# A change to a kernel

A Trainium2 kernel in Tile. Each change is traced through the code before it is run; then its result is given, and at the end why.

## The inputs

From the reference program:

~~~python
kernel_name = 'mk_cond_resid_d1_seqx_r4_d36b50'
def setup_inputs(seed: int=0):
    np.random.seed(seed)
    _w = jnp.asarray
    def _rec_inputs():
        import jax
        import jax.numpy as jnp
        _rk = jax.random.key(seed)
        x = -0.0005207 + 1.001 * jax.random.normal(jax.random.fold_in(_rk, 1), (8, 512, 256), jnp.float32)
        _lenS = 512 - jax.random.randint(jax.random.fold_in(_rk, 7), (8,), 0, max(1, 512 // 4) + 1, jnp.int32)
        _lenS2 = 512 - jax.random.randint(jax.random.fold_in(_rk, 8), (8,), 0, max(1, 512 // 4) + 1, jnp.int32)
        fside_Bx8_0 = jax.random.uniform(jax.random.fold_in(_rk, 11), (8, 8), jnp.float32, 0.0, 0.556406)
        condB_sharedgateprob = jax.random.uniform(jax.random.fold_in(_rk, 12), (8,), jnp.float32, 0.0, 0.794948)
        return (x, fside_Bx8_0, condB_sharedgateprob)
    x, fside_Bx8_0, condB_sharedgateprob = _rec_inputs()
    def _L0_cond_setup():
        import jax, jax.numpy as jnp
        import numpy as np
        E, B, S, D, F = (8, 2, 256, 256, 1024)
        key = jax.random.key(seed)
        ks = jax.random.split(key, 9)
        sc_d = 1.0 / np.sqrt(D)
        sc_f = 1.0 / np.sqrt(F)
        hidden_states = jax.random.normal(ks[0], (B, S, D), dtype=jnp.float32)
        gating_probs = jax.nn.softmax(jax.random.normal(ks[1], (B, E), dtype=jnp.float32), axis=-1)
        shared_gate_prob = jax.nn.sigmoid(jax.random.normal(ks[2], (B, 1), dtype=jnp.float32))
        Wg = jax.random.normal(ks[3], (E, D, F), dtype=jnp.float32) * sc_d
        Wu = jax.random.normal(ks[4], (E, D, F), dtype=jnp.float32) * sc_d
        Wd = jax.random.normal(ks[5], (E, F, D), dtype=jnp.float32) * sc_f
        Sg = jax.random.normal(ks[6], (D, F), dtype=jnp.float32) * sc_d
        Su = jax.random.normal(ks[7], (D, F), dtype=jnp.float32) * sc_d
        Sd = jax.random.normal(ks[8], (F, D), dtype=jnp.float32) * sc_f
        return {'hidden_states': hidden_states, 'gating_probs': gating_probs, 'shared_gate_prob': shared_gate_prob, 'Wg': Wg, 'Wu': Wu, 'Wd': Wd, 'Sg': Sg, 'Su': Su, 'Sd': Sd}
    _L0_cond_all = _L0_cond_setup()
    _L0_cond_in = {k: v for k, v in _L0_cond_all.items() if k in ('Wg', 'Wu', 'Wd', 'Sg', 'Su', 'Sd')}
    del _L0_cond_all
    return {'x': x, 'fside_Bx8_0': fside_Bx8_0, 'condB_sharedgateprob': condB_sharedgateprob, 'L0_cond_Wg': _L0_cond_in['Wg'], 'L0_cond_Wu': _L0_cond_in['Wu'], 'L0_cond_Wd': _L0_cond_in['Wd'], 'L0_cond_Sg': _L0_cond_in['Sg'], 'L0_cond_Su': _L0_cond_in['Su'], 'L0_cond_Sd': _L0_cond_in['Sd']}
~~~

## The kernel

This version passes the check below.

~~~python
from contextlib import ExitStack
from functools import partial
import concourse.bass as bass
import concourse.tile as tile
from concourse import mybir
from concourse.bass import ts
from concourse.masks import make_identity
from concourse._compat import with_exitstack
F32 = mybir.dt.float32
AF = mybir.ActivationFunctionType
ALU = mybir.AluOpType
PSUM = bass.MemoryType.PSUM
@with_exitstack
def kernel_body(
    ctx: ExitStack,
    tc: tile.TileContext,
    x: bass.AP,
    gates: bass.AP,
    shared_gate: bass.AP,
    Wg: bass.AP,
    Wu: bass.AP,
    Wd: bass.AP,
    Sg: bass.AP,
    Su: bass.AP,
    Sd: bass.AP,
    out: bass.AP,
):
    nc = tc.nc
    B, S, D = x.shape
    E, _, F = Wg.shape
    P = 128
    NT = S // P
    NE = E + 1
    NI = 4
    GRP = F // (NI * P)
    NH = B // NI
    CI = (0.0, 1.0, -1.0, 2.0)
    PAIRS = ((1, 0), (0, 2), (3, 0), (1, 2), (3, 1), (3, 2))
    OWN = (0, 1, 2, 3)
    SWAPPED = 5
    const = ctx.enter_context(tc.tile_pool(name="const", bufs=1))
    wpool = ctx.enter_context(tc.tile_pool(name="w", bufs=5))
    atpool = ctx.enter_context(tc.tile_pool(name="at", bufs=3))
    upool = ctx.enter_context(tc.tile_pool(name="u", bufs=3))
    xpool = ctx.enter_context(tc.tile_pool(name="xp", bufs=4))
    vpool = ctx.enter_context(tc.tile_pool(name="v", bufs=3))
    bpool = ctx.enter_context(tc.tile_pool(name="b", bufs=2))
    ppool = ctx.enter_context(tc.tile_pool(name="p", bufs=6))
    ddpool = ctx.enter_context(tc.tile_pool(name="dd", bufs=8))
    hpool = ctx.enter_context(tc.tile_pool(name="h", bufs=11))
    sumpool = ctx.enter_context(tc.tile_pool(name="sum", bufs=8))
    tpool = ctx.enter_context(tc.tile_pool(name="t", bufs=2))
    apool = ctx.enter_context(tc.tile_pool(name="ap", bufs=1))
    zpool = ctx.enter_context(tc.tile_pool(name="z", bufs=6))
    spool = ctx.enter_context(tc.tile_pool(name="s", bufs=4))
    dpool = ctx.enter_context(tc.tile_pool(name="d", bufs=2))
    iopool = ctx.enter_context(tc.tile_pool(name="io", bufs=2))
    dram = ctx.enter_context(
        tc.tile_pool(name="dram", bufs=1, space=bass.MemoryType.DRAM)
    )
    ps_g = ctx.enter_context(tc.tile_pool(name="ps_g", bufs=3, space=PSUM))
    ps_o = ctx.enter_context(tc.tile_pool(name="ps_o", bufs=1, space=PSUM))
    ident = const.tile([P, P], F32, name="ident")
    make_identity(nc, ident)
    gp = nc.gpsimd
    ve = nc.vector
    def weights(e):
        return (Wg[e], Wu[e], Wd[e]) if e < E else (Sg, Su, Sd)
    coef = const.tile([P, NE, B], F32, name="coef")
    gt = const.tile([P, B, E], F32, name="gt")
    sgt = const.tile([P, B], F32, name="sgt")
    def load_gates():
        nc.scalar.dma_start(
            gt.rearrange("p b e -> p (b e)"),
            gates.rearrange("b e -> (b e)").partition_broadcast(P),
        )
        nc.scalar.dma_start(sgt, shared_gate.partition_broadcast(P))
    def make_coef():
        rest = const.tile([P, B], F32, name="rest")
        gp.tensor_scalar(rest, sgt, -1.0, 1.0, ALU.mult, ALU.add)
        for e in range(E):
            gp.tensor_tensor(coef[:, e, :], gt[:, :, e], rest, ALU.mult)
        gp.tensor_copy(coef[:, E, :], sgt)
    def issue_after(later, *first):
        for at in first:
            tc.add_manual_dep(
                later.ins,
                at.ins.name,
                mybir.DependencyInfo(
                    mybir.DependencyClass.NoSync, mybir.DependencyReason.DATA
                ),
                reason="issue order",
            )
    scratch = {}
    backs = {}
    outgoing = []
    carry_on = {}
    xhub = {}
    xdram = {}
    recent = {}
    latest_h = []
    turned = [False, False]
    po_next = [0]
    held = [False, False]
    def new_po(name, turns=False):
        k = po_next[0]
        if held[k]:
            k = 1 - k
        if not turns:
            po_next[0] = 1 - k
        return ps_o.tile([P, S], F32, tag=f"po{k}", name=name), k
    def load_rows(pool, tag, b):
        rows = []
        for c in range(2):
            if pool is not xpool:
                t = pool.tile([P, 2, D], F32, tag=tag, name=f"xin{b}_{c}")
            elif c == 0:
                both = pool.tile([P, NT, D], F32, tag=tag, name=f"xin{b}")
            if pool is xpool:
                t = both[:, 2 * c : 2 * c + 2]
            nc.sync.dma_start(
                t, x[b].rearrange("(p t) d -> p t d", t=NT)[:, 2 * c : 2 * c + 2, :]
            )
            rows.append(t)
        return rows
    def squares(a, b, q):
        return a[b].rearrange("s (k q d) -> q s k d", k=2, d=32)[q]
    def load_turned(to, b):
        at = x[b].rearrange("(c r t) d -> r t c d", r=32, t=NT)
        for k in (1, 0):
            for q in range(4):
                nc.sync.dma_start(
                    to[k][ts(q, 32)].rearrange("r (t c d) -> r t c d", t=NT, d=32),
                    at[:, :, :, ts(4 * k + q, 32)],
                )
    def first_products(u, rows):
        xt = xhub[0, 0] = xpool.tile([P, 2, S], F32, tag="x", name="x0_0")
        banks = []
        for k in range(2):
            pt, n = new_po(f"ptx0_0_{k}")
            turned[n] = True
            banks.append(pt)
        for m in range(2):
            u.bank[0, 0, m] = new_bank(u, m, "c00")
        def half(t, c):
            return t.rearrange("d (l t h) -> d l t h", l=4, h=32)[:, :, 2 * c : 2 * c + 2]
        def bring(c, k):
            at = banks[k].rearrange("d (l t h) -> d t h l", l=4, h=32)
            for t in range(2):
                nc.tensor.transpose(at[:, 2 * c + t], rows[c][:, t, ts(k, P)], ident)
            (nc.scalar.copy if k else ve.tensor_copy)(half(xt[:, k], c), half(banks[k], c))
        def product(c, m):
            nc.tensor.matmul(
                half(u.bank[0, 0, m], c), u.raw[0][:, m, 0], half(xt[:, 0], c),
                start=c == 0, stop=True, skip_group_check=True,
            )
        bring(0, 0)
        bring(0, 1)
        product(0, 0)
        bring(1, 0)
        product(0, 1)
        bring(1, 1)
        product(1, 0)
        product(1, 1)
    def turn_x(h, rows):
        for i in range(1, NI):
            xt = xpool.tile([P, 2, S], F32, tag="x", name=f"x{h}_{i}")
            for n_, k in enumerate((1, 0)):
                pt, n = new_po(f"ptx{h}_{i}_{k}")
                at = pt.rearrange("d (l t h) -> d t h l", l=4, h=32)
                for t in range(NT):
                    nc.tensor.transpose(at[:, t], rows[i][t // 2][:, t % 2, ts(k, P)], ident)
                turned[n] = True
                if k == 1:
                    nc.scalar.copy(xt[:, 1], pt)
                else:
                    made = ve.scalar_tensor_tensor(
                        xt[:, 0], xt[:, 1], -CI[i], pt, ALU.mult, ALU.add
                    )
                    first_order(units[0], made, "x", i)
                if n_ == 1:
                    xhub[h, i] = xt
                yield
    def prepare(h):
        def tile_of(name):
            return iopool.tile([P, 2, S], F32, tag="io", name=f"{name}{h}")
        for i in range(NI):
            to = xdram[h, i] = dram.tile([P, 2, S], F32, tag=f"xd{h}_{i}", name=f"xd{h}_{i}")
            rows = [
                zpool.tile([P, S], F32, tag="z", name=f"xin{i}_{k}_{h}") for k in range(2)
            ]
            load_turned(rows, NI * h + i)
            yield
            yield
            both = tile_of(f"xt{i}_")
            for k in (1, 0):
                ve.transpose(both[:, k], rows[k])
                if k == 0 and CI[i] != 0.0:
                    ve.scalar_tensor_tensor(
                        both[:, 0], both[:, 1], -CI[i], both[:, 0], ALU.mult, ALU.add
                    )
                yield
            yield
            for k in (1, 0):
                nc.sync.dma_start(to[:, k], both[:, k])
            yield
        for p, (i, j) in enumerate(PAIRS):
            d = CI[i] - CI[j]
            to = dram.tile([P, 3, S], F32, tag=f"xs{h}_{p}", name=f"xs{h}_{p}")
            at = {}
            for n in (i, j):
                at[n] = tile_of(f"f{p}_{n}_")
                issue_after(nc.sync.dma_start(at[n], xdram[h, n]), *recent.values())
            yield
            yield
            v, B_i, B_j = at[i][:, 0], at[i][:, 1], at[j][:, 1]
            gp.tensor_tensor(v, v, at[j][:, 0], ALU.subtract)
            if d != 1.0:
                gp.tensor_scalar(v, v, 1.0 / d, 0.0, ALU.mult, ALU.add)
            yield
            gp.tensor_tensor(B_j, v, B_j, ALU.add)
            yield
            gp.tensor_tensor(B_i, v, B_i, ALU.add)
            yield
            yield
            yield
            for k, made in enumerate((v, B_j, B_i)):
                nc.sync.dma_start(to[:, k], made)
            scratch[h, p] = to
            yield
    def load_x(h, i):
        xhub[h, i] = xpool.tile([P, 2, S], F32, tag="x", name=f"x{h}_{i}")
        nc.sync.dma_start(xhub[h, i], xdram[h, i])
    BEHIND = {
        ("b", 3): ("h", 2, 0),
        ("b", 0): ("x", 2), ("v", 1): ("P", 2), ("h", 2): ("P", 3), ("v", 2): ("other", 0, 1),
        ("b", 1): ("add", 0, 0), ("other", 1, 0): ("add", 0, 0), ("h", 3): ("v", 2), ("v", 3): ("X", 0), ("v", 4): ("X", 1), ("v", 5): ("add", 3, 0),
    }
    def first_order(u, made, *what):
        if u.n == 0:
            u.issued[what] = made
            for late, early in BEHIND.items():
                if what in (late, early) and late in u.issued and early in u.issued:
                    issue_after(u.issued[late], u.issued[early])
    def scale_difference(u):
        while u.unscaled:
            v, s = u.unscaled.pop(0)
            nc.scalar.mul(v, v, s)
    def x_difference(u, p):
        i, j = PAIRS[p]
        v = vpool.tile([P, S], F32, tag="v", name=f"v{u.name}_{p}")
        if (u.h, p) not in scratch:
            d = CI[i] - CI[j]
            made = ve.tensor_sub(v, xhub[u.h, i][:, 0], xhub[u.h, j][:, 0])
            first_order(u, made, "v", p)
            if d != 1.0:
                u.unscaled.append((v, 1.0 / d))
                if p < 3:
                    scale_difference(u)
        else:
            recent["v"] = nc.sync.dma_start(v, scratch[u.h, p][:, 0])
        u.V[p] = v
    def x_sums(u, p):
        i, j = PAIRS[p]
        v = u.V[p]
        b = bpool.tile([P, 2, S], F32, tag="b", name=f"b{u.name}_{p}")
        if (u.h, p) not in scratch:
            first_order(u, ve.tensor_add(b[:, 0], v, xhub[u.h, j][:, 1]), "b", p)
            gp.tensor_tensor(b[:, 1], v, xhub[u.h, i][:, 1], ALU.add)
            scratch[u.h, p] = dram.tile(
                [P, 3, S], F32, tag=f"xs{u.h}_{p}", name=f"xs{u.h}_{p}"
            )
            u.store.append((scratch[u.h, p], v, b))
        else:
            recent["b"] = nc.sync.dma_start(b, scratch[u.h, p][:, 1:3])
        u.VB[p] = b
    def store_forms(u):
        for to, v, b in u.store:
            nc.sync.dma_start(to[:, 0], v)
            nc.sync.dma_start(to[:, 1:3], b)
        u.store = []
    def touch_banks():
        banks = [
            pool.tile([P, S], F32, tag=tag, name=f"touch{tag}{k}")
            for pool, tag, n in ((ps_g, "g0", 3), (ps_g, "g1", 3), (ps_o, "po0", 1), (ps_o, "po1", 1))
            for k in range(n)
        ][:-1]
        zero = zpool.tile([P, 2 * S], mybir.dt.bfloat16, tag="z", name="zero")[:, :P]
        ve.memset(zero, 0.0)
        warm = const.tile([P, 1], F32, name="warm")
        nc.scalar.activation(warm, ident[:, 0:1], AF.Silu)
        for bank in banks:
            nc.tensor.matmul(
                bank.rearrange("p (n f) -> p n f", f=P), zero,
                zero.unsqueeze(1).to_broadcast([P, S // P, P]), start=True, stop=True,
            )
    class Unit:
        pass
    units = []
    for h in range(NH):
        for e in range(NE):
            for g in range(GRP):
                u = Unit()
                u.n, u.h, u.e, u.g = len(units), h, e, g
                u.opens = e == 0 and g == 0
                u.closes = e == NE - 1 and g == GRP - 1
                u.name = f"{h}_{e}_{g}"
                u.raw, u.at, u.U, u.W, u.V, u.VB = {}, {}, {}, {}, {}, {}
                u.Ps, u.Ds, u.f, u.bank, u.h_ = {}, {}, {}, {}, {}
                u.sg, u.rows, u.cols, u.X, u.store = {}, {}, {}, {}, []
                u.sums, u.puts, u.unscaled = [], (), []
                u.ad, u.Ud, u.Wd = {}, {}, {}
                u.issued = {}
                units.append(u)
    def load_w(u, i, queue=nc.sync):
        if i not in u.raw:
            u.raw[i] = wpool.tile([P, 2, 2, P], F32, tag="w", name=f"w{u.name}_{i}")
        t = u.raw[i]
        for m in range(2):
            queue.dma_start(
                t[:, m],
                weights(u.e)[m][:, ts(NI * u.g + i, P)].rearrange(
                    "(k p) f -> p k f", p=P
                ),
            )
    def make_at(u, i):
        raw = u.raw[i]
        if CI[i] == 0.0:
            u.at[i] = raw[:, :, 1]
            return
        t = atpool.tile([P, 2, P], F32, tag="at", name=f"at{u.name}_{i}")
        at_of(t, CI[i], raw[:, :, 0], raw[:, :, 1])
        u.at[i] = t
    def at_of(t, c, a, A):
        if c == -1.0:
            gp.tensor_tensor(t, A, a, ALU.subtract)
        else:
            gp.tensor_tensor(t, a, A, ALU.add)
            if c == 2.0:
                gp.tensor_tensor(t, t, a, ALU.add)
    def w_difference(u, p):
        i, j = PAIRS[p]
        U = upool.tile([P, 2, P], F32, tag="u", name=f"u{u.name}_{p}")
        gp.tensor_tensor(U, u.at[i], u.at[j], ALU.subtract)
        u.U[p] = U
    def w_sums(u, p):
        i, j = PAIRS[p]
        d = CI[i] - CI[j]
        W = bpool.tile([P, 2, 2, P], F32, tag="wb", name=f"wb{u.name}_{p}")
        a = [u.raw[k][:, :, 0] for k in (i, j)]
        if d != 1.0:
            for r in range(2):
                nc.scalar.mul(W[:, r], a[r], d)
                a[r] = W[:, r]
        gp.tensor_tensor(W[:, 0], u.U[p], a[0], ALU.subtract)
        gp.tensor_tensor(W[:, 1], a[1], u.U[p], ALU.subtract)
        u.W[p] = W
    def load_d(u):
        t = dpool.tile([P, NI, D], F32, tag="wd", name=f"wd{u.name}")
        r0 = NI * u.g * P
        nc.sync.dma_start(
            t, weights(u.e)[2][r0 : r0 + NI * P].rearrange("(c p) d -> p c d", p=P)
        )
        u.raw_d = t
    def make_ad(u):
        a, A = u.raw_d[:, :, 0:P], u.raw_d[:, :, P : 2 * P]
        t = dpool.tile([P, NI - 1, P], F32, tag="ad", name=f"ad{u.name}")
        for i in range(NI):
            u.ad[i] = A[:, i]
            if CI[i] != 0.0:
                u.ad[i] = t[:, i - 1]
                at_of(u.ad[i], CI[i], a[:, i], A[:, i])
        u.a2 = dpool.tile([P, NI, P], F32, tag="a2", name=f"a2{u.name}", bufs=1)
        gp.tensor_scalar(u.a2, a, 2.0, 0.0, ALU.mult, ALU.add)
    def d_forms(u, p):
        i, j = PAIRS[p]
        lo, hi = min(i, j), max(i, j)
        U = upool.tile([P, P], F32, tag="ud", name=f"ud{u.name}_{p}", bufs=6)
        gp.tensor_tensor(U, u.ad[i], u.ad[j], ALU.subtract)
        W = upool.tile([P, 2, P], F32, tag="wd", name=f"wd{u.name}_{p}", bufs=6)
        at, d = U.unsqueeze(1).to_broadcast([P, 2, P]), CI[i] - CI[j]
        for c, a in ((2.0, u.a2), (1.0, u.raw_d)):
            if d >= c:
                gp.tensor_tensor(W, at, a[:, lo : hi + 1 : hi - lo, 0:P], ALU.subtract)
                at, d = W, d - c
        u.Ud[p] = U
        u.Wd[p] = {lo: W[:, 0], hi: W[:, 1]}
    def new_bank(u, m, name, spare=False):
        if spare and u.n == 0:
            turned[m] = False
            return ps_o.tile([P, S], F32, tag=f"po{m}", name=f"{name}{m}_{u.name}")
        return ps_g.tile([P, S], F32, tag=f"g{m}", name=f"{name}{m}_{u.name}")
    def finish(u, m, i, j, bank):
        if m == 0:
            s = spool.tile([P, S], F32, tag="sg", name=f"sg{i}{j}_{u.name}")
            nc.scalar.activation(s, bank, AF.Silu)
            u.sg[i, j] = s
        else:
            b = NI * u.h + j
            t = hpool.tile([P, S], F32, tag="h", name=f"h{i}{j}_{u.name}")
            made = ve.scalar_tensor_tensor(
                t, u.sg[i, j], coef[:, u.e, b : b + 1], bank, ALU.mult, ALU.mult
            )
            latest_h[:] = u, made
            first_order(u, made, *(("h", i) if i == j else ("h", i, j)))
            u.h_[i, j] = t
    def P_step(u, i, m):
        if (i, i, m) not in u.bank:
            bank = u.bank[i, i, m] = new_bank(u, m, f"c{i}{i}", i == 3)
            nc.tensor.matmul(
                bank, u.raw[i][:, m, 0], xhub[u.h, i][:, 0], start=True, stop=True
            )
        bank = u.bank[i, i, m]
        if i < 3:
            t = ppool.tile([P, S], F32, tag="p", name=f"P{i}{m}_{u.name}")
            nc.scalar.copy(t, bank)
            u.Ps[i, m] = t
        for p, (k, j) in enumerate(PAIRS):
            if max(k, j) == i:
                o = u.Ps[min(k, j), m]
                t = o
                if i < 3:
                    t = zpool.tile([P, S], F32, tag="z", name=f"f{k}{j}{m}_{u.name}")
                made = ve.tensor_sub(t, o, bank) if k == i else ve.tensor_sub(t, bank, o)
                if (i, m) == (3, 0) and u.n:
                    issue_after(made, *units[u.n - 1].puts)
                u.f[p, m] = t
                if (m, j, k) in ((1, 2, 1), (1, 1, 2), (1, 3, 2), (1, 2, 3)):
                    first_order(u, made, "P", i)
    def Q_step(u, i, m):
        bank = u.bank[i, i, m]
        nc.tensor.matmul(
            bank, u.at[i][:, m], xhub[u.h, i][:, 1],
            start=False, stop=True, skip_group_check=True,
        )
        t = ddpool.tile([P, S], F32, tag="dd", name=f"D{i}{m}_{u.name}")
        u.Ds[i, m] = t
        if u.n == 0 and m == 1:
            nc.scalar.copy(t, bank)
        finish(u, m, i, i, bank)
        if u.n or m == 0:
            nc.scalar.copy(t, bank)
    def seed(u, p):
        i, j = PAIRS[p]
        for m in range(2):
            u.bank[j, i, m] = new_bank(u, m, f"c{j}{i}")
            nc.scalar.copy(u.bank[j, i, m], u.f[p, m])
    def R1_step(u, p, m):
        i, j = PAIRS[p]
        bank = u.bank[j, i, m]
        nc.tensor.matmul(
            bank, u.U[p][:, m], u.V[p], start=False, stop=True, skip_group_check=True
        )
        other = new_bank(u, m, f"c{i}{j}")
        u.bank[i, j, m] = other
        made = ve.tensor_sub(other, u.Ds[j, m], bank)
        first_order(u, made, "other", p, m)
        if m == 0:
            issue_after(made, *u.puts)
    def R_step(u, p, m, r):
        i, j = PAIRS[p] if r == 0 else PAIRS[p][::-1]
        bank = u.bank[i, j, m]
        nc.tensor.matmul(
            bank, u.W[p][:, r, m], u.VB[p][:, r],
            start=False, stop=True, skip_group_check=True,
        )
        if r == 1:
            first_order(u, ve.tensor_add(bank, bank, u.Ds[j, m]), "add", p, m)
        finish(u, m, i, j, bank)
    def h_sums(u, p):
        i, j = PAIRS[p]
        if u.n + 1 == len(units):
            return
        u.X[p] = tpool.tile([P, S], F32, tag="t", name=f"X{p}_{u.name}")
        made = (gp if closes(u) and p in (1, 2, 3, 4) else ve).tensor_tensor(
            u.X[p], u.h_[j, i], u.h_[i, j], ALU.subtract
        )
        first_order(u, made, "X", p)
        for k, l in ((i, j), (j, i)):
            for which, n in (("rows", k), ("cols", l)):
                u.sums.append((which, n, (k, l)))
    def add_sum(u):
        which, n, at = u.sums.pop(0)
        sums = getattr(u, which)
        first = n not in sums
        if first:
            sums[n] = sumpool.tile([P, S], F32, tag="sum", name=f"{which}{n}_{u.name}")
        gp.tensor_tensor(sums[n], u.h_[n, n] if first else sums[n], u.h_[at], ALU.add)
    def flush_sums(u, which, n):
        while any(w == which and k == n for w, k, _ in u.sums):
            add_sum(u)
    def closes(u):
        return u.n + (2 if u.h + 1 == NH else 1) == len(units) * (u.h + 1) // NH
    def down(u, acc):
        def tile_of(key):
            acc[key] = apool.tile(
                [P, S], F32, tag=f"acc{key[0]}{key[1]}", name=f"acc{key[0]}{key[1]}_{u.h}"
            )
            return acc[key]
        def put(key, bank, s):
            if key not in acc:
                if s == 1.0:
                    nc.scalar.copy(tile_of(key), bank)
                else:
                    nc.scalar.mul(tile_of(key), bank, s)
            elif s == 1.0:
                return ve.tensor_add(acc[key], bank, acc[key])
            elif s == -1.0:
                return ve.tensor_sub(acc[key], acc[key], bank)
            else:
                return ve.scalar_tensor_tensor(acc[key], bank, s, acc[key], ALU.mult, ALU.add)
        def seeded(key, w, b):
            po, k = new_po(f"{key[0]}{key[1]}_{u.name}")
            full = key in acc and not turned[k]
            turned[k] = False
            if full:
                nc.scalar.copy(po, acc[key])
            nc.tensor.matmul(
                po, w, b, start=not full, stop=True, skip_group_check=full
            )
            return po, full
        def carried(key, w, b):
            po, full = seeded(key, w, b)
            if full:
                nc.scalar.copy(acc[key], po)
            else:
                put(key, po, 1.0)
            return po if full else acc[key]
        def carried_with(key, w, b, half, s):
            po, full = seeded(key, w, b)
            assert full
            ve.scalar_tensor_tensor(
                acc[key], xhub[u.h, key[1]][:, half], s, po, ALU.mult, ALU.add
            )
        def single(key, w, b):
            po, k = new_po(f"{key[0]}{key[1]}_{u.name}")
            turned[k] = False
            nc.tensor.matmul(po, w, b, start=True, stop=True)
            return po, k
        def pair(p):
            i, j = PAIRS[p]
            d = CI[i] - CI[j]
            def first():
                A, k = single(("r", p), u.Wd[p][i], u.h_[i, j])
                put(("B", j), A, 1.0)
                held[k] = True
                return A, k
            def second():
                args = u.Wd[p][j], u.h_[j, i]
                if p in OWN and not closes(u):
                    carried(("S", p), *args)
                    return
                if p in OWN:
                    o, full = seeded(("S", p), *args)
                    if not full:
                        ve.tensor_add(o, o, acc["S", p])
                else:
                    o, _ = single(("s", p), *args)
                put(("B", i), o, -1.0)
                put(("V", p), o, -1.0)
            if closes(u) and p < SWAPPED:
                second()
                yield
                A, k = first()
            else:
                A, k = first()
                yield
                second()
            yield
            nc.tensor.matmul(
                A, u.Ud[p], u.X[p], start=False, stop=True, skip_group_check=True
            )
            if closes(u):
                made = ve.tensor_add(A, A, acc["V", p])
                if latest_h[0] is u:
                    issue_after(made, latest_h[1])
                u.puts = put(("b", i), A, 1.0 / d), put(("b", j), A, -1.0 / d)
            else:
                put(("V", p), A, 1.0)
            held[k] = False
            po_next[0] = 1 - k
            yield
        done = {}
        for what in (0, 1, 2, 3, 4, "p0", "q0", 5, "q1", "p1", "q2", "p2", "q3", "p3"):
            if isinstance(what, int):
                yield from pair(what)
                continue
            i = int(what[1])
            extra = carry_on.get(u.n)
            if extra is not None and extra[0] == what:
                flush_sums(u, "rows" if what[0] == "p" else "cols", i)
                if what[0] == "p":
                    key, w, b = ("b", i), u.raw_d[:, i, 0:P], u.rows[i]
                else:
                    key, w, b = ("B", i), u.ad[i], u.cols[i]
                carried_with(key, w, b, *extra[1:])
            elif what[0] == "p":
                flush_sums(u, "rows", i)
                done[what] = carried(("b", i), u.raw_d[:, i, 0:P], u.rows[i])
            else:
                flush_sums(u, "cols", i)
                po, _ = single(("q", i), u.ad[i], u.cols[i])
                put(("B", i), po, 1.0)
                done[what] = po
            if closes(u) and f"p{i}" in done and f"q{i}" in done:
                if CI[i] != 0.0:
                    put(("B", i), done[f"p{i}"], -CI[i])
                for r in (0, 1):
                    ends[u.h, i, r] = acc["bB"[r], i]
            yield
    BACK = [(0, 1), (0, 0), (2, 1), (2, 0), (1, 1), (1, 0), (3, 1), (3, 0)]
    def turn_back(h, i, r):
        if i not in backs:
            backs[i] = iopool.tile([P, S // 32, 2, 32], F32, tag="io", name=f"to{h}_{i}")
        t = backs[i]
        ve.transpose(t[:, :, r], ends.pop((h, i, r)).rearrange("p (c d) -> p c d", d=32))
        if (i, 1 - r) not in BACK[BACK.index((i, r)):]:
            for q in range(4):
                outgoing.append((squares(out, NI * h + i, q), t[ts(q, 32)]))
    last_rows = {}
    tails = {}
    ended = {}
    end_rows = {}
    def end_step(kind, i):
        b = NI * (NH - 1) + i
        if kind == "turn":
            t = iopool.tile([P, 2, S], F32, tag="io", name=f"end{i}")
            for r in range(2):
                ve.transpose(t[:, r], ends.pop((NH - 1, i, r)))
            ended[i] = t
        elif kind == "store":
            to = end_rows[i] = dram.tile([S, D], F32, tag=f"end{i}", name=f"endrows{i}")
            at = to.rearrange("(c r t) d -> r t c d", r=32, t=NT)
            for r in range(2):
                for q in range(4):
                    outgoing.append((
                        at[:, :, :, ts(4 * r + q, 32)],
                        ended[i][ts(q, 32), r].rearrange("r (t c d) -> r t c d", t=NT, d=32),
                    ))
        elif kind == "x":
            last_rows[i] = load_rows(xpool, "x", b)
        elif kind == "load":
            at = end_rows[i].rearrange("(p t) d -> p t d", t=NT)
            end_rows[i] = []
            for c in range(2):
                t = sumpool.tile([P, 2, D], F32, tag="sum", name=f"endin{i}_{c}")
                nc.sync.dma_start(t, at[:, 2 * c : 2 * c + 2])
                end_rows[i].append(t)
        else:
            for xr, t in zip(last_rows[i], end_rows[i]):
                gp.tensor_tensor(xr, xr, t, ALU.add)
    def tail(u, i, j, c, *only):
        final = j == NI - 1 and c == 1
        for t in only or range(2):
            first = (j, c, t) not in tails
            if first and t and not final:
                first, tails[j, c, t] = False, tails[j, c, 0]
            elif first:
                pool, tag = (ps_g, f"g{c}") if j == 2 or final and t else (ps_o, f"po{c}")
                tails[j, c, t] = pool.tile([P, 2, D], F32, tag=tag, name=f"tail{j}_{c}_{t}")
            nc.tensor.matmul(
                tails[j, c, t][:, t], u.h_[i, j][:, ts(2 * c + t, P)], u.raw_d[:, i],
                start=first, stop=True, skip_group_check=True,
            )
    def store_rows(j, c, *only):
        b = NI * (NH - 1) + j
        xr = last_rows[j][c]
        for t in only or (slice(0, 2),):
            ve.tensor_add(xr[:, t], tails[j, c, only[0] if only else 0][:, t], xr[:, t])
            at = out[b].rearrange("(p c t) d -> p c t d", c=2, t=2)[:, c]
            nc.sync.dma_start(at[:, t], xr[:, t])
    def hub_steps(u):
        steps = "Q00 Q01 P10 P11 P20 P21 Q10 Q11 Q20 Q21 P30 P31 R00 "
        last = "R01 Q30 S10 Q31" if u.n == 0 else "Q30 R01 Q31"
        for what in (steps + last).split():
            yield what[0], int(what[1]), int(what[2])
    def gate_up(u, nxt):
        def differences(p):
            x_difference(u, p)
            w_difference(u, p)
        def sums(p):
            x_sums(u, p)
            w_sums(u, p)
        for p, make in ((0, w_difference), (0, w_sums), (1, w_difference), (1, w_sums)):
            if u.n != 1 or (p, make) != (1, w_sums):
                make(u, p)
        if u.n == 1:
            for _ in range(2):
                add_sum(units[0])
        if u.n:
            make_at(u, 3)
        if u.n != 1:
            w_difference(u, 2)
        ahead = ((0, x_difference), (0, x_sums), (1, x_difference), (1, x_sums), (2, x_difference))
        if u.n:
            for p, make in ahead:
                make(u, p)
        step = 0
        for kind, i, m in hub_steps(u):
            if (kind, i, m) == ("P", 3, 0) and u.n or (kind, i, m) == ("Q", 1, 0) and u.n == 0:
                seed(u, 0)
            if (kind, i, m) == ("P", 3, 0) and u.n == 0:
                seed(u, 1)
            if kind == "Q":
                Q_step(u, i, m)
                if u.n == 0 and (i, m) == (3, 1):
                    for p, make in ahead[3:]:
                        make(u, p)
            elif kind == "P":
                P_step(u, i, m)
                if u.n == 0 and m == 1 and i in (1, 3):
                    for p, make in ahead[:2] if i == 1 else ahead[2:3]:
                        make(u, p)
            else:
                R1_step(u, 0 if kind == "R" else 1, m)
            step += 1
            if u.n == 1 and step == 4:
                w_difference(u, 2)
                w_sums(u, 1)
            at = range(10, 16) if u.n in LATE_FORMS else range(3, 14, 2)
            if step == at[0] - 1 and u.n and nxt is not None:
                make_ad(u)
            if step in at and u.n and nxt is not None:
                d_forms(u, at.index(step))
            yield
        if u.n == 0:
            make_ad(u)
            for p in range(2):
                d_forms(u, p)
        for p in range(len(PAIRS)):
            last = p + 1 == len(PAIRS)
            if p + 3 < len(PAIRS):
                (differences if u.n else partial(w_difference, u))(p + 3)
            if nxt is not None:
                if p >= 2:
                    load_w(nxt, p - 2)
                    if p < 5:
                        make_at(nxt, p - 2)
            store_forms(u)
            if p == 5 and nxt is not None:
                load_d(nxt)
            if not last and u.n:
                seed(u, p + 1)
            for m in range(2):
                if not last and (u.n or p or m):
                    R1_step(u, p + 1, m)
                elif last and nxt is not None:
                    P_step(nxt, 0, m)
                if u.n or p or m:
                    yield
                for r in range(2):
                    R_step(u, p, m, r)
                    if m == 1 and r == 1:
                        h_sums(u, p)
                        if u.n == 0 and p + 2 < len(PAIRS):
                            seed(u, p + 2)
                        if p + 2 < len(PAIRS):
                            sums(p + 2)
                        if u.n == 0 and p + 2 < len(PAIRS):
                            d_forms(u, p + 2)
                        if u.n == 0 and p < 2:
                            x_difference(u, p + 3)
                    if u.n == 0 and (p, m, r) == (3, 0, 1):
                        x_difference(u, 5)
                    if (p, m, r) in ((1, 0, 0), (3, 1, 0)):
                        scale_difference(u)
                    yield
    HUB = "GGD" * 8
    BLOCK = "GGDGGDGGD"
    CROWDED = "GGD" * 6 + "GDGGGD"
    ORDER = HUB + BLOCK * 6
    OPENING = CROWDED + BLOCK * 6
    FIRST = "TGGTGGTGG" + "G" * 16 + BLOCK * 5
    LAST = CROWDED + BLOCK + "GGXGGXGGX" * 5 + "X" * 19
    TAILS = [
        tuple(int(n) for n in what)
        for what in (
            "000 100 001 101 200 201 300 301 110 111 010 011 210 211 310 311 "
            "220 020 120 221 021 121 330 030 130 331 320 321 031 230 1310 2310 1311 2311"
        ).split()
    ]
    END_STEPS = {
        7: (("turn", 0), ("store", 0)), 16: (("turn", 1), ("store", 1)), 18: (("x", 0),),
        20: (("turn", 2), ("store", 2), ("x", 1)), 22: (("load", 0), ("x", 2)),
        24: (("turn", 3), ("store", 3), ("x", 3)), 28: (("add", 0),), 30: (("load", 1),),
        34: (("add", 1),), 37: (("load", 2),), 40: (("add", 2),), 44: (("load", 3),),
        47: (("add", 3),),
    }
    for i in range(NI):
        c = CI[i]
        for what, half, s in (("p", 0, 1.0), ("q", 1, 1.0 + c * c), ("p", 1, c), ("q", 0, c)):
            if s != 0.0:
                carry_on[3 + len(carry_on)] = f"{what}{i}", half, s
    TAKE = 22
    LATE_FORMS = (1, len(units) // NH, len(units) // NH + 1)
    ends = {}
    since_close = 1000
    AHEAD_AT = (8, 11, 14, 17, 20)
    BACK_AT = (6,10,11,13,15,18,20,23)
    HAND = {mybir.EngineType.PE, mybir.EngineType.Pool}
    by_hand = ExitStack()
    by_hand.enter_context(tc.manual_schedule(engines=HAND))
    first_by_hand = ExitStack()
    first_by_hand.enter_context(
        tc.manual_schedule(engines={mybir.EngineType.Activation})
    )
    load_w(units[0], 0, nc.scalar)
    load_gates()
    touch_banks()
    loaded = []
    for i in range(NI):
        loaded.append(load_rows(hpool, "h", i))
        if i:
            load_w(units[0], i)
    turning = turn_x(0, loaded)
    first_products(units[0], loaded[0])
    for m in range(2):
        P_step(units[0], 0, m)
    load_d(units[0])
    make_coef()
    for i in range(NI):
        make_at(units[0], i)
    behind, acc, ahead = iter(()), {}, prepare(1)
    for u in units:
        final = u.closes
        if u.opens and u.h:
            since_close = 0
        nxt = units[u.n + 1] if u.n + 1 < len(units) else None
        g = gate_up(u, nxt)
        nG = nD = 0
        for what in FIRST if u.n == 0 else LAST if nxt is None else OPENING if u.opens else ORDER:
            if what == "G":
                if nG == TAKE:
                    for _ in behind:
                        pass
                    if u.opens:
                        acc = {}
                    behind = down(u, acc) if nxt is not None else iter(())
                if final and nxt is not None and nG in (18, 21, 24, 27):
                    load_x(u.h + 1, (nG - 18) // 3)
                if nxt is None:
                    for what_, i in END_STEPS.get(nG, ()):
                        end_step(what_, i)
                if outgoing:
                    nc.sync.dma_start(*outgoing.pop(0))
                if nG > TAKE and nG % 2 == 0 and u.sums:
                    add_sum(u)
                for _ in range(2 if u.n in LATE_FORMS else 1):
                    if nG < TAKE and u.n and units[u.n - 1].sums:
                        add_sum(units[u.n - 1])
                next(g)
                nG += 1
            elif what == "T":
                for _ in range(2):
                    next(turning, None)
            elif what == "X":
                i, *at = TAILS.pop(0)
                tail(u, i, *at)
                if all(list(other[1:])[: len(at)] != at for other in TAILS):
                    store_rows(*at)
            else:
                next(behind, None)
                since_close += 1
                nD += 1
                if u.n >= 2 and nD in AHEAD_AT:
                    next(ahead, None)
                if u.opens and since_close in BACK_AT:
                    turn_back(u.h - 1, *BACK[BACK_AT.index(since_close)])
        for _ in g:
            pass
        if u.closes:
            for _ in ahead:
                pass
        if u.n == 0:
            first_by_hand.close()
        for _ in turning:
            pass
    by_hand.close()
_INS = [
    "x",
    "fside_Bx8_0",
    "condB_sharedgateprob",
    "L0_cond_Wg",
    "L0_cond_Wu",
    "L0_cond_Wd",
    "L0_cond_Sg",
    "L0_cond_Su",
    "L0_cond_Sd",
]
_OUTS = [((8, 512, 256), "float32")]
def kernel(**inputs):
    import numpy as _np
    import concourse.bacc as _bacc
    import concourse.tile as _tile
    from concourse import mybir as _mybir
    from concourse.bass_utils import run_bass_kernel_spmd as _run
    nc = _bacc.Bacc("TRN2", target_bir_lowering=False, num_devices=1)
    arrays, args = {}, []
    for name in _INS:
        a = _np.ascontiguousarray(inputs[name])
        arrays[f"in_{name}_dram"] = a
        args.append(nc.dram_tensor(f"in_{name}_dram", a.shape, _mybir.dt.from_np(a.dtype), kind="ExternalInput").ap())
    for i, (shape, dtype) in enumerate(_OUTS):
        dt = _mybir.dt.from_np(_np.dtype(dtype))
        args.append(nc.dram_tensor(f"out_{i}_dram", shape, dt, kind="ExternalOutput").ap())
    with _tile.TileContext(nc) as tc:
        kernel_body(tc, *args)
    r = _run(nc, [arrays], core_ids=[0])
    got = tuple(r.results[0][f"out_{i}_dram"] for i in range(len(_OUTS)))
    return got[0]
~~~

## The check

Each version is built for the chip and then run in the instruction-level simulator with its race detector on. The run must end, and the outputs must be finite and agree with the reference within bounds. A version can fail by a data race, a semaphore race, a deadlock, NaN or inf, wrong values, a read of memory that it has not written, or a refusal by the build. The simulator fills memory that was never written with NaN and refuses most reads of bytes that still belong to an earlier tile. Tile gives a tile its slot at its first write; tiles of one tag take their slots in the order in which the code first writes them, while other ready work may be reordered; a deadlock over slots is found when the kernel is built.

## Change 1, to the kernel above

~~~diff
--- before.py
+++ after.py
@@ -47,8 +47,8 @@
     bpool = ctx.enter_context(tc.tile_pool(name="b", bufs=2))
     ppool = ctx.enter_context(tc.tile_pool(name="p", bufs=6))
     ddpool = ctx.enter_context(tc.tile_pool(name="dd", bufs=8))
-    hpool = ctx.enter_context(tc.tile_pool(name="h", bufs=11))
-    sumpool = ctx.enter_context(tc.tile_pool(name="sum", bufs=8))
+    hpool = ctx.enter_context(tc.tile_pool(name="h", bufs=3))
+    sumpool = ctx.enter_context(tc.tile_pool(name="sum", bufs=1))
     tpool = ctx.enter_context(tc.tile_pool(name="t", bufs=2))
     apool = ctx.enter_context(tc.tile_pool(name="ap", bufs=1))
     zpool = ctx.enter_context(tc.tile_pool(name="z", bufs=6))
@@ -61,6 +61,7 @@
     ps_g = ctx.enter_context(tc.tile_pool(name="ps_g", bufs=3, space=PSUM))
     ps_o = ctx.enter_context(tc.tile_pool(name="ps_o", bufs=1, space=PSUM))
     ident = const.tile([P, P], F32, name="ident")
+    sums = sumpool.tile([P, 8, S], F32, name="sums")
     make_identity(nc, ident)
     gp = nc.gpsimd
     ve = nc.vector
@@ -112,7 +113,9 @@
     def load_rows(pool, tag, b):
         rows = []
         for c in range(2):
-            if pool is not xpool:
+            if pool is sums:
+                t = sums[:, 2 * b + c].rearrange("p (t d) -> p t d", d=D)
+            elif pool is not xpool:
                 t = pool.tile([P, 2, D], F32, tag=tag, name=f"xin{b}_{c}")
             elif c == 0:
                 both = pool.tile([P, NT, D], F32, tag=tag, name=f"xin{b}")
@@ -308,8 +311,8 @@
                 u.raw, u.at, u.U, u.W, u.V, u.VB = {}, {}, {}, {}, {}, {}
                 u.Ps, u.Ds, u.f, u.bank, u.h_ = {}, {}, {}, {}, {}
                 u.sg, u.rows, u.cols, u.X, u.store = {}, {}, {}, {}, []
-                u.sums, u.puts, u.unscaled = [], (), []
-                u.ad, u.Ud, u.Wd = {}, {}, {}
+                u.sums, u.puts, u.unscaled, u.summed = [], (), [], set()
+                u.ad, u.Ud, u.Wd, u.hp = {}, {}, {}, {}
                 u.issued = {}
                 units.append(u)
     def load_w(u, i, queue=nc.sync):
@@ -397,7 +400,13 @@
             u.sg[i, j] = s
         else:
             b = NI * u.h + j
-            t = hpool.tile([P, S], F32, tag="h", name=f"h{i}{j}_{u.name}")
+            if i == j:
+                t = hpool.tile([P, S], F32, tag="h", name=f"h{i}{j}_{u.name}")
+            else:
+                lo, hi = min(i, j), max(i, j)
+                if (lo, hi) not in u.hp:
+                    u.hp[lo, hi] = hpool.tile([P, 2, S], F32, tag="hp", name=f"hp{lo}{hi}_{u.name}", bufs=4)
+                t = u.hp[lo, hi][:, int(i > j)]
             made = ve.scalar_tensor_tensor(
                 t, u.sg[i, j], coef[:, u.e, b : b + 1], bank, ALU.mult, ALU.mult
             )
@@ -476,18 +485,41 @@
             u.X[p], u.h_[j, i], u.h_[i, j], ALU.subtract
         )
         first_order(u, made, "X", p)
+        left = []
         for k, l in ((i, j), (j, i)):
             for which, n in (("rows", k), ("cols", l)):
-                u.sums.append((which, n, (k, l)))
+                if (which, n) not in u.summed:
+                    u.summed.add((which, n))
+                    u.sums.append((((which, n),), (k, l)))
+                else:
+                    left.append((which, n))
+        if left:
+            u.sums.append((tuple(left), (min(i, j), max(i, j))))
+    def slot(which, n):
+        return n if which == "rows" else 7 - n
     def add_sum(u):
-        which, n, at = u.sums.pop(0)
-        sums = getattr(u, which)
-        first = n not in sums
-        if first:
-            sums[n] = sumpool.tile([P, S], F32, tag="sum", name=f"{which}{n}_{u.name}")
-        gp.tensor_tensor(sums[n], u.h_[n, n] if first else sums[n], u.h_[at], ALU.add)
+        if not u.sums:
+            return
+        what, at = u.sums.pop(0)
+        if len(what) == 1:
+            (which, n), = what
+            getattr(u, which)[n] = sums[:, slot(which, n)]
+            gp.tensor_tensor(sums[:, slot(which, n)], u.h_[n, n], u.h_[at], ALU.add)
+            return
+        lo, hi = at
+        pair = u.hp[at]
+        if len(what) == 4:
+            gp.dma_start(
+                sums[:, lo : hi + 1 : hi - lo], pair, accum_op=ALU.add
+            )
+            gp.dma_start(
+                sums[:, 7 - hi : 7 - lo + 1 : hi - lo], pair, accum_op=ALU.add
+            )
+        else:
+            assert {n for _, n in what} == {lo}
+            gp.dma_start(sums[:, lo : 7 - lo + 1 : 7 - 2 * lo], pair, accum_op=ALU.add)
     def flush_sums(u, which, n):
-        while any(w == which and k == n for w, k, _ in u.sums):
+        while any((which, n) in what for what, _ in u.sums):
             add_sum(u)
     def closes(u):
         return u.n + (2 if u.h + 1 == NH else 1) == len(units) * (u.h + 1) // NH
@@ -643,7 +675,7 @@
             at = end_rows[i].rearrange("(p t) d -> p t d", t=NT)
             end_rows[i] = []
             for c in range(2):
-                t = sumpool.tile([P, 2, D], F32, tag="sum", name=f"endin{i}_{c}")
+                t = sums[:, 2 * i + c].rearrange("p (t d) -> p t d", d=D)
                 nc.sync.dma_start(t, at[:, 2 * c : 2 * c + 2])
                 end_rows[i].append(t)
         else:
@@ -809,7 +841,7 @@
     touch_banks()
     loaded = []
     for i in range(NI):
-        loaded.append(load_rows(hpool, "h", i))
+        loaded.append(load_rows(sums, "h", i))
         if i:
             load_w(units[0], i)
     turning = turn_x(0, loaded)
~~~

### Trace

1. The hunks.
- `hpool` 11 → 3 bufs, `sumpool` 8 → 1.
- New tile `sums` [128, 8, 512] fp32, 16 KiB per partition, alive for the whole kernel.
- `load_rows`: the rows of batch b go to `sums[:, 2*b + c]`.
- `Unit`: new `summed`, `hp`.
- `finish`: diagonal h keeps tag "h"; off-diagonal h goes into a pair tile, tag "hp", [128, 2, 512], 4 slots.
- `h_sums`, `slot`, `add_sum`, `flush_sums`: first sums on Pool, later ones by accumulating gpsimd DMA into `sums`.
- `end_step("load")` writes `sums[:, 2*i + c]`.
- The opening `load_rows(sums, ...)`.

2. Space. Before: h 11 × 2 KiB plus sum 8 × 2 KiB = 38 KiB. After: h 6, hp 16, sums 16 = 38 KiB. Unchanged. The accumulating DMA is issued from gpsimd, the engine the Trainium skill "DMA: Bandwidth & Descriptors" requires for accumulation; both operands are in SBUF and each destination element is named once.

3. Queue of `h_sums` in a unit, PAIRS (1,0), (0,2), (3,0), (1,2), (3,1), (3,2).
- p=0: singles rows1, cols0, rows0, cols1.
- p=1 (0,2): rows0 left, cols2 new, rows2 new, cols0 left. Two singles, then a left entry with n = {0}, at (0,2).
- p=2 (3,0): rows3 new, cols0 left, rows0 left, cols3 new. Left entry n = {0}, at (0,3).
- p=3, 4, 5: one four-way entry each.

The `assert` holds, since lo = 0 both times. The single on rows3 reads `u.h_[3, 3]` and `u.h_[3, 0]`; the single on cols3 reads `u.h_[3, 3]` too.

4. Values. `pair[:, 0]` = h[lo,hi], `pair[:, 1]` = h[hi,lo]. Rows: slice `lo : hi+1 : hi-lo` gives rows lo += h[lo,hi], rows hi += h[hi,lo], correct. Cols: slots 7-hi, 7-lo are cols hi += h[lo,hi], cols lo += h[hi,lo], correct. Two-way: `0:8:7` is rows0 += h[0,hi], cols0 += h[hi,0], correct. Each slot is first written by its single, which precedes every accumulation in the FIFO.

5. Does "h" with 3 slots hold four diagonal tiles? Take unit 0. `hub_steps` gives 13 steps plus "R01 Q30 S10 Q31", 17 in all, nG 0..16. Q01 (nG 1) writes h00, Q11 (nG 7) h11, Q21 (nG 9) h22, Q31 (nG 16) h33. All are DVE `scalar_tensor_tensor` in `finish`. Before the change the loaded rows also used the tag; now only these four do. h33 is the fourth tile, so it needs h00, h11 or h22 released. No earlier unit exists to blur the count.

6. When are those released? In unit 0 the readers of h[n,n] are the singles of `add_sum`: `gp.tensor_tensor(sums[:, slot(which, n)], u.h_[n, n], u.h_[at], ALU.add)`. h11 is read by entries 1 and 4 (rows1, cols1), h00 by entries 2 and 3. These need h10 and h01 from pair 0's `R_step(u, 0, 1, r)`. They are traced at `nG > TAKE and nG % 2 == 0`: nG 24, 26, 28, 30, unless `flush_sums` comes sooner, and "p0" in `down` lies after 15 yields of pairs. For unit 0 the (p=0, m=0) yield is skipped, so nG 17, 18 are R_step m=0, nG 19 is R1_step(1, 1), nG 20, 21 are R_step m=1 with `h_sums(u, 0)` at 21. h00 frees after the add at nG 28, h11 after nG 30. The writer of h33 at nG 16 therefore waits on Pool work traced at nG 28.

7. A late release only deadlocks if the releasing work depends on h33's write. Pool and PE are under `manual_schedule` (`HAND`), and in unit 0 ACT too (`first_by_hand`); DVE is free to move. How `manual_schedule` orders is not printed; the kernel's hand-built sequences treat it as trace order, and the test proceeds on that. Chains from h33's write:
- It reads PSUM bank c33 m=1. In unit 0 `new_bank(u, m, "c33", i == 3)` is `ps_o` tag po1, 1 slot. po1 is held until h33 is written.
- It reads `sg33`, tag "sg", 4 slots.
- `BEHIND` has `("h", 3): ("v", 2)`, h33 after v2, harmless. Nothing there is placed after ("h", 3).

8. The po chain. At nG == 22 `behind = down(u, acc)`. FIRST is "TGGTGGTGG" (nG 0..5), 16 G (nG 6..21), then BLOCK: G22, G23, D, G24, G25, D, G26, G27, D, G28. The first D: `first()` → `single` takes po[k] and sets `held[k]`. The second D: `second()` → `carried` → `seeded` → `new_po` takes the other bank. Whatever `po_next` was, po1 is taken by a PE matmul traced before nG 26. That matmul waits for h33's write. All later PE instructions queue behind it, from nG 24 (if k = 1) or nG 26 on. `po_next`: two `new_po` in `first_products`, six in `turn_x`, eight flips, back to 0. So D1 uses po0 and D2, traced after G25, uses po1 and blocks PE.

9. Does Pool reach the add at nG 28 without PE work from nG 26 on? Pair p=1 covers nG 22..27: R1 m=0 (22), R_step r=0, 1 (23, 24), R1 m=1 (25), R_step m=1 r=0 (26), r=1 (27). In nG 27 come `h_sums(u, 1)` (DVE, as `closes(u)` is false), `sums(3)` and `d_forms(u, 3)`, all traced before the add at nG 28. `x_sums(u, 3)` allocates `b`, tag "b", 2 slots: b1 and b2 are live, and b3 needs one. b1 is read by `u.VB[1][:, r]` in the matmuls of nG 26 and 27, b2 by later ones. Pool's `gp.tensor_tensor(b[:, 1], v, xhub[...], ALU.add)` writes into b3, so it waits for those matmuls. `w_sums(u, 3)` has the same need on tag "wb", 2 slots, with Pool writes.

10. The cycle closes: h33 write needs an "h" slot → h00 released by the Pool add at nG 28 (h11 at 30, h22 later) → Pool is held at nG 27 for a "b" slot → matmuls of nG 26, 27 → PE is held behind D2's matmul → po1 → h33's write. By the end of nG 26 only rows1 and cols0 are added, so h00 still owes rows0 and h11 owes cols1. No slot frees. With 11 slots h33 found one at once.

11. Remaining places. The loaded rows in `sums` are read by transposes traced in the T steps, before any single overwrites them; Tile tracks that write-after-read. Successive accumulating DMAs on one slot are read-modify-writes of a tracked tile; whether the builder records the destination read is not printed. The last unit would keep all four diagonals for `tail`, a further strain on 3 slots, but it lies much later.

12. Weighing. Values and space hold. The slot cycle in unit 0 holds on any schedule that keeps PE and Pool in traced order, and it is found at build, ahead of any race in the run. A possible race among the accumulating DMAs ranks second. The forecast is a deadlock over the "h" tag.

Verdict before the run: it deadlocks (chance of passing: 7 in 100).

### Result

The version deadlocked.

~~~text
DeadlockException: Deadlock detected!
Tile wd0_1_0_1108 (needed by I-1109, InstDMACopy from kernel.py::364) is waiting for a slot of tag 'wd' of pool 'd' (bufs=2); all of that tag's slots are held by wd0_0_0_193, wd0_0_1_656.
Tile h33_0_0_0_365 (needed by I-366, InstTensorScalarPtr from kernel.py::410) is waiting for a slot of tag 'h' of pool 'h' (bufs=3); all of that tag's slots are held by h00_0_0_0_246, h11_0_0_0_320, h22_0_0_0_330.
Tile S0_0_0_0_455 (needed by I-456, InstMatmult from kernel.py::550) is waiting for a slot of tag 'po1' of pool 'ps_o' (bufs=1); all of that tag's slots are held by c331_0_0_0_341.
Tile b0_0_0_3_472 (needed by I-474, InstTensorTensor from kernel.py::272) is waiting for a slot of tag 'b' of pool 'b' (bufs=2); all of that tag's slots are held by b0_0_0_1_367, b0_0_0_2_417.
Tile c301_0_0_0_453 (needed by I-454, InstTensorTensor from kernel.py::465) is waiting for a slot of tag 'g1' of pool 'ps_g' (bufs=3); all of that tag's slots are held by c021_0_0_0_403, c031_0_0_0_415, c201_0_0_0_334.
Tile w0_0_1_2_610 (needed by I-611, InstDMACopy from kernel.py::323) is waiting for a slot of tag 'w' of pool 'w' (bufs=5); all of that tag's slots are held by w0_0_0_1_155, w0_0_0_2_160, w0_0_0_3_165, w0_0_1_0_493, w0_0_1_1_548.
If the tiles on a line above must be live at the same time, raise bufs= for their tag or give some of them another tag.
  line 938, in kernel: with _tile.TileContext(nc) as tc:
~~~

## Trying a fix

Steps 5 to 10 found it: h33_0_0_0_365 waits for tag 'h' (bufs=3) and holds c331_0_0_0_341, on which S0_0_0_0_455 waits. The repair must supply a fourth diagonal slot; 2 KiB comes from "sg", where trace order needs two of four.

~~~diff
--- before.py
+++ after.py
@@ -48,10 +48,10 @@
     ppool = ctx.enter_context(tc.tile_pool(name="p", bufs=6))
     ddpool = ctx.enter_context(tc.tile_pool(name="dd", bufs=8))
-    hpool = ctx.enter_context(tc.tile_pool(name="h", bufs=3))
+    hpool = ctx.enter_context(tc.tile_pool(name="h", bufs=4))
     sumpool = ctx.enter_context(tc.tile_pool(name="sum", bufs=1))
     tpool = ctx.enter_context(tc.tile_pool(name="t", bufs=2))
     apool = ctx.enter_context(tc.tile_pool(name="ap", bufs=1))
     zpool = ctx.enter_context(tc.tile_pool(name="z", bufs=6))
-    spool = ctx.enter_context(tc.tile_pool(name="s", bufs=4))
+    spool = ctx.enter_context(tc.tile_pool(name="s", bufs=3))
     dpool = ctx.enter_context(tc.tile_pool(name="d", bufs=2))
     iopool = ctx.enter_context(tc.tile_pool(name="io", bufs=2))
~~~

Each unit writes four diagonals, whose singles end by nG 42, so h33 no longer waits. SBUF stays near 207.1 of about 208 KiB: "h" gains 2 KiB and "sg" loses 2. In the last unit h31 waits for a tail matmul to free an "hp" slot; three "sg" slots still let PE reach it. A hidden fault in the accumulating DMAs is the main remaining risk, judged smaller than the chance of a pass. Chance of passing: 77 in 100.

The patched version passed the check.

The pass confirms that four "h" slots remove the deadlock and that three "sg" slots suffice; the patched version was not run on a chip. It cures the fault and gives up one "sg" slot of slack. The fit of about 207.1 KiB was not measured apart from the build, and neither of the two changed lines was tested alone. "Each unit writes four diagonals, whose singles end by nG 42" is false for the last unit, where `h_sums` returns early and `tail` is their reader.

## Why change 1 failed

The deciding rule is Tile's slot rule, stated with the check: a tile takes its slot at its first write, and a deadlock over slots is found at build. It bites because in unit 0 the fourth diagonal's write also empties a PSUM bank of tag `po1`, which has one slot. Before the change, 11 slots let that write go ahead of the sums that read the earlier diagonals.

On a chip. The build stops while the instructions are being ordered, so no program exists and nothing reaches a chip.

The trace in hindsight. Steps 5 and 8 to 10 hold. One detail of step 11 is false: the rows of batch 0 are transposed in `first_products`, before the loop, and only batches 1 to 3 in the T steps; all are still traced before the first single.

Step 7 rested on `manual_schedule` meaning trace order, which is not printed; the message fits that reading without stating it. Step 11 left open whether accumulating DMAs on one slot of `sums` are ordered: the patched version has them unchanged and the race detector accepted them, which settles the doubt for the simulator only. The last unit's need for four diagonals in `tail` is also met by four slots.

To carry over. When a change splits a tag and cuts its `bufs`, count the tiles of that tag written before the last reader of any one of them. If they exceed the slots, check whether the work that must run before that reader needs anything that the waiting write holds back: its result, an engine's place in order, or a slot of another tag, as the single slot of `po1` here.
